# A change to a kernel

A Trainium2 kernel in raw Bass. Each change is traced through the code before it is run; then its result is given, and at the end why.

## The inputs

From the reference program:

~~~python
kernel_name = 'mk_seq_postln_d2_jaxref_r8_3b80ca'
~~~

The reference program's inputs, by name, type and shape:

~~~text
L0_attn_x: float32 [1, 1024, 256]
L0_attn_z: float32 [4, 256, 256]
L0_attn_W_bc: float32 [128, 256]
L0_attn_W_dt: float32 [256, 64]
L0_attn_b_dt: float32 [256]
L0_attn_A_log: float32 [256, 32]
L0_attn_D_param: float32 [256]
L0_ffn_wq_gate: int32 [704, 256]
L0_ffn_s_gate: float32 [704]
L0_ffn_wq_up: int32 [704, 256]
L0_ffn_s_up: float32 [704]
L0_ffn_wq_down: int32 [256, 704]
L0_ffn_s_down: float32 [256]
L1_attn_W_in_states: float32 [512, 256]
L1_attn_W_in_gates: float32 [512, 256]
L1_attn_conv_w: float32 [512, 4]
L1_attn_conv_b: float32 [512]
L1_attn_W_dt: float32 [128, 512]
L1_attn_W_b: float32 [16, 512]
L1_attn_W_c: float32 [16, 512]
L1_attn_W_dtproj: float32 [512, 128]
L1_attn_b_dtproj: float32 [512]
L1_attn_A_log: float32 [512, 16]
L1_attn_D: float32 [512]
L1_attn_W_out: float32 [256, 512]
L1_ffn_ln1_w: float32 [256]
L1_ffn_ln2_w: float32 [256]
L1_ffn_wq: float32 [256, 2048]
L1_ffn_wk: float32 [256, 2048]
L1_ffn_wv: float32 [256, 2048]
L1_ffn_wo: float32 [2048, 256]
L1_ffn_gate_w: float32 [16, 256]
L1_ffn_eg_w: float32 [16, 176, 256]
L1_ffn_eu_w: float32 [16, 176, 256]
L1_ffn_ed_w: float32 [16, 256, 176]
L1_ffn_sg_w: float32 [352, 256]
L1_ffn_su_w: float32 [352, 256]
L1_ffn_sd_w: float32 [256, 352]
~~~

## The kernel

This version passes the check below. Parts that the changes do not touch are left out, as marked.

~~~python
from collections import deque
from contextlib import ExitStack
from dataclasses import dataclass
from functools import partial
import numpy as np
import concourse.bass as bass
from concourse import mybir
ALU = mybir.AluOpType
ACT = mybir.ActivationFunctionType
AX = mybir.AxisListType
F32 = mybir.dt.float32
BF16 = mybir.dt.bfloat16
I32 = mybir.dt.int32
P = 128
TOKENS, DIM = 1024, 256
SIZES = (256, 256, 256, 256)
CHUNKS, LAST = len(SIZES), len(SIZES) - 1
START = [sum(SIZES[:c]) for c in range(CHUNKS)]
T, TB = max(SIZES), max(SIZES) // P
KD = DIM // P
# ... lines 21 to 23 left out
FT = -(-HIDDEN0 // P)
ZERO_POINT = 128.0
INNER1, STATE1, TAPS = 512, 16, 4
K1 = INNER1 // P
HALVES1 = K1 // 2
PAIR = 2
HEADS, HEAD = 16, 128
EXPERTS, TOPK, EXPERT_I, SHARED_I = 16, 6, 176, 352
MT = EXPERTS * EXPERT_I // P
# ... lines 33 to 36 left out
PARTS = 3
UNITS = (STATE0, STATE1 * HALVES1)
STATES = (STATE0, STATE1)
SCAN_BANKS, DRIVES, SLOTS, ROWS, PROBS = 3, 3, 3, 5, 4
WO_GROUP = 4
GROUPS = [list(range(i, min(i + 2, MT + ST))) for i in range(MT, MT + ST, 2)]
GROUPS += [list(range(i, min(i + 2, MT))) for i in range(0, MT, 2)]
N_GROUPS = len(GROUPS)
SHARED_GROUPS = -(-ST // 2)
# ... lines 46 to 48 left out
LENT = 2
# ... lines 50 to 52 left out
def last_in(slot):
    return GROUP_OF[max(range(slot, len(FETCHES), DEPTH))]
# ... lines 55 to 72 left out
SCORED = [(c, h, qb) for c in range(CHUNKS) for h in range(HEADS) for qb in range(blocks(c))]
PRODUCTS = [(c, h, j) for c in range(CHUNKS) for h in range(HEADS) for j in range(key_groups(c))]
class Signal:
    def __init__(self, sem, per, step=1):
        self.sem, self.per, self.step = sem, per, step
    def at(self, c, i=-1):
        return (c * self.per + (i if i >= 0 else self.per + i) + 1) * self.step
class Order:
    def __init__(self, sem):
        self.sem, self.count = sem, 0
# ... lines 83 to 88 left out
    def wait_ge(self, signal, c, i=-1):
        self.wait_value(signal.sem, signal.at(c, i))
# ... lines 91 to 93 left out
            self.engine.wait_ge(sem, value)
class Idle:
# ... lines 96 to 102 stand in the diff
    fetch_head = rms_square = rms_mean = rms_scale = rms_turn = residual = place = make_v = make_qk = nothing
    score = invert = turn = apply = even_out = turn_out = project_out = nothing
    fetch_expert = store = route = route_rank = route_pick = turn_weights = up_gate = up = weigh_up = down = nothing
    finish_sum = finish = nothing
# ... lines 107 to 109 left out
class Stage:
    run: partial
    parts: tuple
    after: tuple = ()
    gives: tuple = ()
    bank: tuple = ()
    among: tuple = WORK
    until: tuple = ()
    lag: float = 0.2
    user: tuple = ()
    holder: tuple = ()
# ... lines 121 to 131 left out
DMA = "sp", 0.3
TABLE = 1.3
class Lane:
    def __init__(self, stages, bonus=0.0, window=12):
        self.stages, self.bonus, self.window = stages, bonus, window
        self.queue, self.over = deque(), False
    def candidates(self):
        while len(self.queue) < self.window and not self.over:
            stage = next(self.stages, "over")
            if stage == "over":
                self.over = True
            elif stage is None:
                break
            else:
                self.queue.append([stage, 0, 0.0])
        blocked = set()
        for entry in self.queue:
            stage, i, _ = entry
            if stage.parts[i][0] not in blocked:
                yield entry
            blocked.update(engine for engine, _ in stage.parts[i:])
    def emitted(self, entry, over):
        entry[1] += 1
        entry[2] = over
        if entry[1] == len(entry[0].parts):
            self.queue.remove(entry)
class Units:
    def __init__(self, p, reached):
        self.p, self.reached, self.order, self.next = p, reached, [], [(0, 0), (0, 0)]
    def lanes(self):
        return [Lane(self.fetches(), 1.0, 1), Lane(self.decays(), 0.9), Lane(self.drives()), Lane(self.scans()),
                Lane(self.weighs(), 0.15), Lane(self.carries(), 1.0), Lane(self.adds()), Lane(self.skips(), 0.5)]
# ... lines 164 to 249 left out
    def adds(self):
        for unit in self.each():
# ... lines 252 to 259 left out
                            ("y", 0, layer + half))
            elif c == 0:
# ... lines 262 to 269 stand in the diff
    def skips(self):
        for unit in self.each():
# ... lines 272 to 279 left out
class Chain:
    def __init__(self, p):
        self.p = p
    def lanes(self):
        return [Lane(self.first(), 1.0, 8), Lane(self.second(), 1.5, 16)]
    def softplus(self, c, g, given, use):
        p, size, layer = self.p, SIZES[c], min(g, 1)
        yield Stage(partial(p.softplus_abs, c, g), (act(size, size),), (given,), (("abs", c, g),),
                    user=("softplus", c, g))
        yield Stage(partial(p.softplus_x, c, g), (dve(size, size),), (("abs", c, g),),
# ... lines 290 to 303 stand in the diff
                        until=("read", "dt", c))
            yield from self.softplus(c, 0, ("dt", c), ("dt", c))
    def normalize(self, c, j):
# ... lines 307 to 310 left out
        after = (("out", c - 2),) if j == 2 and c > 1 else ()
# ... lines 312 to 321 left out
        size, n = SIZES[c], blocks(c)
# ... lines 323 to 339 left out
        for kt in range(K1 + 1):
# ... lines 341 to 355 left out
    def behind(self, c):
        p = self.p
        size, n = SIZES[c], blocks(c)
# ... lines 359 to 362 left out
        yield Stage(partial(p.to_tokens, c, 2), (pe_turn(2 * n),), (("s2", c),),
                    (("tok", c, 2), ("scratch", "y", c)), ("tok", c, 2), until=("normed", c, 2))
        yield from self.normalize(c, 2)
    def second(self):
# ... lines 367 to 375 stand in the diff
    def lanes(self):
        return [Lane(self.into_heads(), 0.4, 8), Lane(self.projections(), 0.4, 8), Lane(self.scores(), 0.5, 6),
                Lane(self.products(), 0.6, 8), Lane(self.results(), 0.7, 8), Lane(self.experts(), 0.3, 2),
                Lane(self.routing(), 0.8, 8), Lane(self.hidden(), 0.5, 6), Lane(self.weighed(), 0.6, 4),
                Lane(self.sums(), 0.7, 6)]
    def rms(self, c, r, given):
        p, size, n = self.p, SIZES[c], blocks(c)
# ... lines 383 to 386 left out
        free = ()
        if c:
            free = (("raised", c - 1, N_GROUPS - 1),) if r else (("qk_mm", c - 1, HEADS - 1), ("v_mm", c - 1, HEADS - 1))
        yield Stage(partial(p.rms_turn, c, r), (pe_turn(2 * n), act(size + 90, size + 90)),
                    (("scaled", c, r), *free), (("hT", c, r), ("hn", c, r)), ("rms", c, r))
    def into_heads(self):
        p = self.p
        for c in range(CHUNKS):
            for h in range(HEADS):
# ... lines 396 to 402 stand in the diff
                if c:
                    yield Stage(partial(p.place, c, h), (DMA,), self.kv_free(c, h), (("past", c, h),), lag=4.0)
    def kv_free(self, c, h):
        bc, bh = divmod(c * HEADS + h - 3, HEADS)
        free = (("av", bc, bh),) if bc >= 0 else ()
# ... lines 408 to 410 left out
    def past(self, c, h):
        return (("past", c, h),) if c else ()
    def projections(self):
        p = self.p
        for c in range(CHUNKS):
            size, n = SIZES[c], blocks(c)
            for h in range(HEADS):
# ... lines 418 to 420 left out
                bc, bh = divmod(c * HEADS + h - 2, HEADS)
                if bc >= 0:
                    given += (("scored", bc, bh),)
                yield Stage(partial(p.make_qk, c, h), (pe(*[size] * 4), act(size, size)), given,
                            (("qk", c, h), ("qk_mm", c, h)), ("qk", c, h))
    def scores(self):
# ... lines 427 to 433 stand in the diff
            if bc >= 0:
                after += (("evened", bc, bh),)
# ... lines 436 to 439 left out
    def products(self):
        p = self.p
        def turn(i):
# ... lines 443 to 445 left out
            after = (("probs", c, h, blocks(c) - 1),)
# ... lines 447 to 460 left out
        for i, (c, h, j) in enumerate(PRODUCTS):
            first = c and (h, j) == (0, 0)
# ... lines 463 to 468 left out
    def results(self):
        p = self.p
        for c in range(CHUNKS):
            n, size = blocks(c), SIZES[c]
            for h in range(HEADS):
                yield Stage(partial(p.invert, c, h), (dve(2),), (("probs", c, h, n - 1),), (("inverse", c, h),))
                bc, bh = divmod(c * HEADS + h - 2, HEADS)
                free = (("aoT", bc, bh),) if bc >= 0 else ()
                yield Stage(partial(p.even_out, c, h), (act(*[HEAD + 100] * n),),
                            (("av", c, h), ("inverse", c, h), *free), (("evened", c, h),))
                bc, bh = divmod(c * HEADS + h - 4, HEADS)
                free = (("x4", bc, bh // WO_GROUP),) if bc >= 0 else ()
                yield Stage(partial(p.turn_out, c, h), (pe_turn(n), act(size)), (("evened", c, h), *free),
                            (("aoT", c, h),), ("out", c, h))
                if h % WO_GROUP == WO_GROUP - 1:
# ... lines 484 to 490 stand in the diff
            for n in range(len(FETCHES)):
                i = n % DEPTH
# ... lines 493 to 499 stand in the diff
                    after = (("qk_mm", c, HEADS - 4 + LENT), ("v_mm", c, HEADS - 4 + LENT))
                yield Stage(partial(p.fetch_expert, c, n), (DMA,), after, (("expert", c, n),), lag=4.5)
# ... lines 502 to 514 left out
    def hidden(self):
        p = self.p
        for c in range(CHUNKS):
            for g, tiles in enumerate(GROUPS):
                width = len(tiles) * SIZES[c]
                free = (("down", c, g - 3),) if g >= 3 else ()
# ... lines 521 to 532 left out
    def sums(self):
        p = self.p
        for c in range(CHUNKS):
            n = blocks(c)
            for g, tiles in enumerate(GROUPS):
                done = "raised" if g < SHARED_GROUPS else "weighted"
                yield Stage(partial(p.down, c, g), (pe(*[DIM] * len(tiles) * n),), ((done, c, g),),
                            (("down", c, g),), ("acc", c) if g == 0 else (), until=("moe", c) if g == 0 else ())
            yield Stage(partial(p.finish_sum, c), (("dve", 1.0 + 0.85 * n), POOL_POWER),
# ... lines 542 to 554 stand in the diff
    while True:
        best = None
        for lane in lanes:
            for entry in lane.candidates():
                stage, i, ready = entry
                engine, us = stage.parts[i]
# ... lines 561 to 586 left out
        engine, us = stage.parts[i]
# ... lines 588 to 641 left out
def build_program(nc, d, out):
    ctx = ExitStack()
    with ctx:
        def sb(name, shape, dt=F32):
            return ctx.enter_context(nc.sbuf_tensor(name, shape, dt))
        def many(name, n, shape, dt=F32):
            return [sb(f"{name}{i}", shape, dt) for i in range(n)]
        def semaphore(name):
            return ctx.enter_context(nc.semaphore(name))
        def signal(name, per, step=1):
            return Signal(semaphore(name), per, step)
# ... lines 653 to 664 left out
        ident_b = sb("ident_b", [P, P], BF16)
        mask_b = sb("mask_b", [P, P], BF16)
        earlier = sb("earlier", [P, EXPERTS * EXPERTS], BF16)
        spread_b = sb("spread_b", [PARTS * EXPERTS, MT * P], BF16)
# ... lines 669 to 671 left out
        d0_plus1 = sb("d0_plus1", [P, KD])
# ... lines 673 to 677 left out
        wq_gate = sb("wq_gate", [P, KD, HIDDEN0], I32)
        wq_up = sb("wq_up", [P, KD, HIDDEN0], I32)
        wq_down = sb("wq_down", [P, FT, DIM], I32)
        w_in1 = sb("w_in1", [P, KD, 2 * INNER1])
        w_x1 = sb("w_x1", [P, K1, P + 2 * STATE1])
        w_dtproj = sb("w_dtproj", [P, INNER1])
        w_out1 = sb("w_out1", [P, K1, DIM])
        w_router = sb("w_router", [P, KD, EXPERTS])
        w_gate0, w_up0, w_down0 = (w[:, :, :].bitcast(F32) for w in (wq_gate, wq_up, wq_down))
        h_end = [sb("h_end0", [P, STATE0, KD]), sb("h_end1", [P, STATE1, K1])]
        a_rate = [a0, a1]
# ... lines 689 to 709 stand in the diff
        xn = s
        x3 = many("x3", 2, [P, TB, DIM])
        hn = sb("hn", [P, TB, DIM])
        hTs = many("hT", 2, [P, KD, T])
        x4 = sb("x4", [P, TB, DIM])
        stats_b = many("stats_b", 3, [P, TB, 10])
        w_o = sb("w_o", [P, HEADS, DIM])
# ... lines 717 to 744 left out
        first_in = semaphore("first_in")
        ffn_in = semaphore("ffn_in")
        mamba_in = semaphore("mamba_in")
        moe_in = semaphore("moe_in")
        FIRST_IN, FFN_IN, MAMBA_IN, MOE_IN = 4 * 16, 3 * 16, 4 * 16, 6 * 16
        zeroed = Signal(semaphore("zeroed"), 5)
        a_raised = Signal(semaphore("a_raised"), 2)
        a_ready = Signal(semaphore("a_ready"), 3)
        halved = Signal(semaphore("halved"), 3)
        adjusted = Signal(semaphore("weights_adjusted"), 4)
        rows_in = [semaphore(f"rows_in{i}") for i in range(len(rows))]
        decayed = semaphore("decayed")
        driven = semaphore("driven")
        scanned = semaphore("scanned")
        weighed = semaphore("weighed")
        carried = semaphore("carried")
        added = semaphore("added")
        summed = semaphore("summed")
        skipped0 = signal("skipped0", KD)
        skipped1 = signal("skipped1", K1)
        x0_in = signal("x0_in", 1, 16)
        dbc_mm = signal("dbc_mm", 1)
        dbc_ready = signal("dbc_ready", 1)
        rows_stored = [signal("rows0_stored", 2, 16), signal("rows1_stored", 2, 16)]
        dt_mm = signal("dt_mm", 1)
        sp_abs = [signal("softplus0_abs", 2), signal("softplus1_abs", 4)]
# ... lines 771 to 774 left out
        w_ready = [signal("w0_ready", 1), signal("w1_ready", 2)]
        tok_mm = signal("to_tokens_mm", 3)
# ... lines 777 to 790 left out
        gate_tanh = signal("gate_tanh", 2)
        gate_ready = signal("gate_ready", 2)
# ... lines 793 to 799 stand in the diff
        delta_mm = signal("delta_mm", 2)
        y_gated = signal("y_gated", 1)
# ... lines 802 to 811 left out
        kv_in = [semaphore(f"kv_in{i}") for i in range(len(kv))]
        kv_stored = [signal(f"kv_stored{i}", HEADS // 2, 16) for i in range(2)]
        qk_mm = signal("qk_mm", HEADS)
        q_ready = signal("q_ready", HEADS)
        k_ready = signal("k_ready", HEADS)
        v_mm = signal("v_mm", HEADS)
        v_ready = signal("v_ready", HEADS)
        score_mm = semaphore("score_mm")
        neg_max = semaphore("neg_max")
        exped = semaphore("exped")
        inverted = signal("inverted", HEADS)
        turn_mm = semaphore("turn_mm")
        pt_scalar = semaphore("pt_moved_scalar")
        pt_vector = semaphore("pt_moved_vector")
# ... lines 826 to 851 left out
        def wait_unit(e, sem, c, layer, k=-1):
            if c >= 0:
                e.wait_value(sem, plan.unit[c, layer, k if k >= 0 else UNITS[layer] + k] + 1)
# ... lines 855 to 860 left out
        def wait_slot_free(e, c, layer, k):
            before = plan.unit[c, layer, k] - len(state)
            if before >= 0:
                bc, bl, bk = plan.order[before]
                if bc == 0:
                    e.wait_value(summed, plan.sum_of[bc, bl, bk] + 1)
                else:
                    e.wait_value(added, plan.add_of[bc, bl, bk + (bk % STATES[bl] == 0)] + 1)
# ... lines 869 to 873 left out
                e.wait_value(added, plan.add_of[c, layer, k] + 1)
# ... lines 875 to 883 stand in the diff
            at = plan.users.index(user)
# ... lines 885 to 889 left out
            elif kind == "y":
                e.wait_ge(tok_mm, which[0], 2)
# ... lines 892 to 927 left out
        def wait_kv_free(e, c, h):
# ... lines 929 to 934 left out
            if bh == HEADS - 1:
                for i in KV_HALVES:
                    e.wait_ge(moe_down, bc, last_in(i))
        def wait_probs_free(e, c, h, qb):
            u = scores(c, h, qb) - 1 - len(probs)
            if u >= 0:
                bc, bh, _ = SCORED[u]
                e.wait_value(turn_mm, turns(bc, bh, key_groups(bc) - 1))
# ... lines 943 to 953 left out
        def by_tile(t, size):
            return t.rearrange("p (a b) -> p a b", b=size)
        class Sync(Idle):
            engine = "sp"
            def __init__(self, e):
                self.e, self.dma = e, e.engine.dma_start
            def begin(self):
                for tile, name in ((cols[:, :], "cols"), (w_bc0[:, :, :], "w_bc0"), (w_dt0[:, :], "w_dt0"),
# ... lines 962 to 984 stand in the diff
                e.wait_ge(rows_stored[layer], c)
                src = bc_of(layer, c)[part_of(layer, k)[1]].partition_broadcast(P)
                self.dma(rows[g % len(rows)][:, :, 0:SIZES[c]], src).then_inc(rows_in[g % len(rows)], 16)
            def fetch_head(self, c, h):
                e = self.e
                bc, bh = divmod(head(c, h) - 4, HEADS)
                if bc >= 0:
                    e.wait_ge(qk_mm, bc, bh)
                    e.wait_ge(v_mm, bc, bh)
                if h == LENT:
                    e.wait_ge(moe_down, c - 1, last_in(HEAD_SLOT))
                self.dma(head_w[h % 4][:, :], d["w_head"][h]).then_inc(head_in[h % 4].sem, 16)
            def place(self, c, h):
# ... lines 998 to 1002 left out
                self.dma(kv[kv_slot(c, h)][:, :, 0:START[c]],
                         kv_dram[h, :, :, 0:START[c]]).then_inc(kv_in[kv_slot(c, h)], 16)
            def fetch_expert(self, c, n):
# ... lines 1006 to 1008 left out
                elif i in OWN:
                    e.wait_ge(moe_down, c - 1, last_in(i))
# ... lines 1011 to 1028 left out
        class Tensor(Idle):
# ... lines 1030 to 1038 left out
            def take(self, use, signal_, c, n=-1):
                return self.take_bank(plan.bank[use], signal_.sem, signal_.at(c, n))
# ... lines 1041 to 1050 left out
            def add_up(self, g, c, layer, k):
# ... lines 1052 to 1059 left out
                to = sum_of(c, layer, half)
                for i in range(PAIR):
                    done = self.matmul(to[:, i, :], ident[:, :], tiles[:, i, :], start=n == 0 and i == 0,
                                       stop=n == STATES[layer] - 1, skip_group_check=True)
                done.then_inc(summed, 1)
            def dbc(self, c):
# ... lines 1066 to 1072 stand in the diff
                size = SIZES[c]
                self.e.wait_ge(dbc_ready, c)
                b = self.take(("dt", c), sp_x[0], c)
                for k in range(KD):
                    mm = self.project(b[:, k * size:(k + 1) * size], [w_dt0[:, k * P:(k + 1) * P]],
                                      [dbc[0:RANK0, 0:size]])
                mm.then_inc(dt_mm.sem, 1)
# ... lines 1080 to 1086 stand in the diff
                size = SIZES[c]
                self.e.wait_ge(normed, c, j)
                b = self.take(("ch", c, j), xT_ready, c, j)
                self.turned(b, [(k * size + tb * P, xn[:, tb * DIM + k * P:tb * DIM + (k + 1) * P])
                                for k in range(KD) for tb in range(blocks(c))]).then_inc(ch_mm.sem, 1)
            def ffn_up(self, c, i):
                e, n, size = self.e, min(P, HIDDEN0 - i * P), SIZES[c]
                e.wait_ge(xT_ready, c, 0)
                e.wait_ge(adjusted, 0, 2)
# ... lines 1096 to 1295 left out
        class Scalar(Idle):
# ... lines 1297 to 1299 left out
            def begin(self):
                self.e.wait_value(first_in, FIRST_IN)
                for tile, name, n in ((a0, "A_log0", STATE0), (a1, "A_log1", STATE1)):
                    at, size = COLS[name]
                    self.activation(tile[:, :, :], cols[:, at:at + size].rearrange("p (k n) -> p k n", n=n),
                                    ACT.Exp).then_inc(a_raised.sem, 1)
            def decay(self, g, c, layer, k):
# ... lines 1307 to 1309 left out
                before = g - len(scan_bank)
                if before >= 0:
# ... lines 1312 to 1314 left out
                    else:
                        e.wait_value(weighed, before + 1)
# ... lines 1317 to 1323 stand in the diff
                if c == LAST:
                    return
# ... lines 1326 to 1330 left out
            def dbc(self, c):
# ... lines 1332 to 1335 left out
                self.activation(dbc[:, 0:size], bank_of("dbc", c)[:, 0:size], ACT.Copy).then_inc(dbc_ready.sem, 1)
                e.wait_ge(dbc_ready, c)
# ... lines 1338 to 1340 left out
            def softplus_abs(self, c, g):
# ... lines 1342 to 1352 left out
            def softplus_log(self, c, g):
# ... lines 1354 to 1356 left out
                self.activation(es, es, ACT.Exp, scale=-1.0).then_inc(sp_exp[layer].sem, 1)
# ... lines 1358 to 1371 left out
                                scale=half_b1[0:n, i:i + 1]).then_inc(ffn_tanh.sem, 1)
            def hs(self, c, g):
# ... lines 1374 to 1387 stand in the diff
                e, size = self.e, SIZES[c]
                b = bank_of("x", c)
# ... lines 1390 to 1398 left out
            def gate(self, c, g):
# ... lines 1400 to 1403 left out
                                by_tile(bank_of("gate", c, g)[:, 0:2 * size], size), ACT.Tanh,
# ... lines 1405 to 1509 left out
        class Vector(Idle):
# ... lines 1511 to 1535 left out
            def chore(self, i):
                e = self.e
                if i < 3:
                    e.wait_value(ffn_in, FFN_IN)
                    weight = (wq_gate, wq_up, wq_down)[i]
                    self.ts(weight[:, :, :].bitcast(F32), weight[:, :, :], -ZERO_POINT, None,
                            ALU.add).then_inc(adjusted.sem, 1)
                elif i == 3:
                    e.wait_value(mamba_in, MAMBA_IN)
                    self.ts(w_x1[:, :, :], w_x1[:, :, :], 0.5, None, ALU.mult).then_inc(adjusted.sem, 1)
            def scan(self, i, g, c, layer, k):
                e, size, (half, n) = self.e, SIZES[c], part_of(layer, k)
                kt = PAIR * half + i
                if i == 0:
                    e.wait_value(decayed, g + 1)
                    e.wait_value(driven, g + 1)
# ... lines 1552 to 1554 left out
                done = e.engine.tensor_tensor_scan(states, states, drive[g % len(drive)][:, i, 0:size],
                                                   h_end[layer][:, n, kt:kt + 1], ALU.mult, ALU.add)
                if i == PAIR - 1:
                    done.then_inc(scanned, 1)
            def weigh(self, g, c, layer, k):
# ... lines 1560 to 1563 left out
                self.tt(slot_of(c, layer, k), by_tile(unit_bank(g, size), size), rows_of(g, c, 1),
                        ALU.mult).then_inc(weighed, 1)
            def skip0(self, c):
                e, y, size = self.e, sum_of(c, 0, 0), SIZES[c]
# ... lines 1568 to 1574 stand in the diff
                wait_sum(e, c, 1, half)
                e.wait_ge(halved, 0, 0)
                for i in range(PAIR):
                    kt = PAIR * half + i
                    self.stt(hs[:, kt, 0:size], hs[:, kt, 0:size], half_d1[:, kt:kt + 1], y[:, i, :], ALU.mult,
                             ALU.add).then_inc(skipped1.sem, 1)
            def softplus_x(self, c, g):
# ... lines 1582 to 1588 left out
                            ALU.max).then_inc(sp_x[layer].sem, 1)
            def softplus_sum(self, c, g):
# ... lines 1591 to 1597 stand in the diff
                e.wait_ge(sp_ln[layer], c, half)
                self.settle()
                self.tt(ls, ls, cs, ALU.min).then_inc(*self.order.tick())
                self.settle()
                self.tt(cs, es, cs, ALU.subtract).then_inc(*self.order.tick())
                e.wait_ge(sp_x[layer], c, 2 * half + 1)
# ... lines 1604 to 1611 stand in the diff
                    e.wait_ge(hs_ready, c)
                    self.stt(to_w, hs[:, 2 * half:2 * half + 2, 0:size], 0.5, to, ALU.mult,
# ... lines 1614 to 1620 stand in the diff
                self.settle()
                for tb in range(len(x)):
# ... lines 1623 to 1625 left out
            def scaled(self, to, x, st):
                for tb, (t, tokens) in enumerate(zip(to, x)):
                    done = self.ts(t, tokens, st[:, tb, 6:7], st[:, tb, 9:10], ALU.subtract, ALU.mult)
# ... lines 1629 to 1631 left out
            def norm_stats(self, c, j):
                self.e.wait_ge(tok_mm, c, j)
                self.statistics(self.tokens(c, j), stats[(3 * c + j) % 2]).then_inc(var_ready.sem, 1)
            def norm_scale(self, c, j):
                e, st, x = self.e, stats[(3 * c + j) % 2], self.tokens(c, j)
                e.wait_ge(rstd, c, j)
                if j < 2:
                    if j == 0:
                        wait_scratch(e, "ffn", c)
                    to = [xn[:, tb * DIM:(tb + 1) * DIM] for tb in range(blocks(c))]
                else:
                    e.wait_ge(moe_added, c - 2)
                    to = [x3[c % 2][:, tb, :] for tb in range(blocks(c))]
                self.scaled(to, x, st).then_inc(normed.sem, 1)
            def ffn_up(self, c, i):
                e, n, size = self.e, min(P, HIDDEN0 - i * P), SIZES[c]
                b, to = bank_of("ffn", c, i), hid[0:n, i, 0:size]
                e.wait_ge(ffn_tanh, c, i)
                self.stt(to, to, 1.0, b[0:n, 0:size], ALU.add, ALU.mult).then_inc(ffn_gated.sem, 1)
                e.wait_ge(halved, 0)
                e.wait_ge(ffn_gated, c, i)
                self.stt(to, b[0:n, size:2 * size], gate_up[0:n, i:i + 1], to, ALU.mult,
                         ALU.mult).then_inc(hid_ready.sem, 1)
            def ffn_down(self, c):
# ... lines 1656 to 1658 left out
                for k in range(KD):
                    done = self.stt(s[:, k * size:(k + 1) * size], b[:, k * size:(k + 1) * size], col("s_down", k),
                                    xT[0][:, k, 0:size], ALU.mult, ALU.add)
                done.then_inc(ffn_added.sem, 1)
            def conv_taps(self, c, kt):
                e, size = self.e, SIZES[c]
                e.wait_ge(y_mm, c - 1)
                e.wait_ge(hs_in, c, kt // 2)
                self.ts(hs[:, kt, 0:size], pad_hs[:, kt, 0:size], col("conv_w", kt * TAPS), col("conv_b", kt),
                        ALU.mult, ALU.add).then_inc(*self.order.tick())
                for j in range(1, TAPS):
                    self.settle()
# ... lines 1671 to 1683 stand in the diff
                e.wait_ge(gate_tanh, c, g)
                self.stt(to, to, 1.0, by_tile(bank_of("gate", c, g)[:, 0:2 * size], size), ALU.add,
                         ALU.mult).then_inc(gate_ready.sem, 1)
            def gate_y(self, c):
# ... lines 1688 to 1690 left out
                self.stt(hs[:, :, 0:size], gate[:, :, 0:size], 0.5, hs[:, :, 0:size], ALU.mult,
                         ALU.mult).then_inc(y_gated.sem, 1)
# ... lines 1693 to 1698 left out
            def rms_mean(self, c, r):
                e, st, n = self.e, stats_b[r], blocks(c)
                e.wait_ge(squared[r], c)
                self.ts(st[:, 0:n, 1], st[:, 0:n, 0], 1.0 / DIM, RMS_EPS, ALU.mult, ALU.add).then_inc(mean_sq[r].sem, 1)
            def rms_scale(self, c, r):
# ... lines 1704 to 1707 left out
                done.then_inc(rms_scaled[r].sem, 1)
# ... lines 1709 to 1817 left out
            def weigh_up(self, c, g):
# ... lines 1819 to 1824 left out
                self.tt(to, to, bank_of("moe_weigh", c, g)[:, 0:upto], ALU.mult).then_inc(moe_weighed.sem, 1)
            def finish_sum(self, c):
# ... lines 1827 to 1832 left out
                self.statistics([x4[:, tb, :] for tb in range(n)], st).then_inc(final_var.sem, 1)
# ... lines 1834 to 1839 left out
        class Pool(Idle):
            engine = "pool"
            def __init__(self, e):
                self.e, self.tt = e, e.engine.tensor_tensor
            def drive(self, g, c, layer, k):
                e, size, (half, _) = self.e, SIZES[c], part_of(layer, k)
# ... lines 1846 to 1852 stand in the diff
                if c == 0 or n == 0:
                    return
                e.wait_value(weighed, g + 1)
                to = sum_of(c, layer, half)
                if n > 1:
                    e.wait_value(added, plan.add_of[c, layer, k - 1] + 1)
                    so_far = to
# ... lines 1860 to 1866 stand in the diff
                        e.wait_ge(skipped1, c - 1)
                self.tt(to, so_far, slot_of(c, layer, k), ALU.add).then_inc(added, 1)
            def to_power(self, st, to, of, n):
                return self.tt(st[:, 0:n, to], st[:, 0:n, of], neg_half[:, 0:n], ALU.pow)
# ... lines 1871 to 1886 left out
        vector = Vector(Stream(nc.vector), Order(semaphore("vector_order")))
# ... lines 1888 to 1936 left out
    earlier = np.tile((e[None, :] < e[:, None]).astype(np.float32).reshape(1, -1), (P, 1))
    arrays = {
        "x0T": tiles_of(a["L0_attn_x"][0].T),
# ... lines 1940 to 1942 left out
        "wq_gate": tiles_of(a["L0_ffn_wq_gate"].T),
        "wq_up": tiles_of(a["L0_ffn_wq_up"].T),
        "wq_down": tiles_of(a["L0_ffn_wq_down"].T),
        "w_in1": tiles_of(np.concatenate([a["L1_attn_W_in_states"], a["L1_attn_W_in_gates"]]).T),
        "w_x1": tiles_of(np.concatenate([a["L1_attn_W_dt"], a["L1_attn_W_b"], a["L1_attn_W_c"]]).T),
        "w_dtproj": a["L1_attn_W_dtproj"].T,
        "w_out1": tiles_of(a["L1_attn_W_out"].T),
        "w_router": tiles_of(a["L1_ffn_gate_w"].T),
        "w_head": qkv,
        "w_o": tiles_of(a["L1_ffn_wo"]),
# ... lines 1953 to 1967 left out
~~~

## The check

Each version is built for the chip and then run in the instruction-level simulator with its race detector on. The run must end, and the outputs must be finite and agree with the reference within bounds. A version can fail by a data race, a semaphore race, a deadlock, NaN or inf, wrong values, a read of memory that it has not written, or a refusal by the build. The simulator fills memory that was never written with NaN and refuses most reads of bytes that still belong to an earlier tile. The race detector takes semaphore waits and drains, with what follows from them, as order. Queue order serves between TensorE's matmuls and transposes, except in the row-tile case below; on another engine it does not order a compute instruction's write after an earlier compute instruction's read, whatever the distance. It also counts as data races, when nothing orders them, two engines on one PSUM bank and 32-partition quadrant, reads included; two matmuls from different row tiles of one tiling mode into one bank and quadrant; and two Pool instructions in which different Q7 cores both read or both write the same 16 partitions, the cores being counted from each operand's start partition. A wait on an engine's compute instruction covers its earlier compute instructions. Most reads of SBUF or PSUM bytes last written under another tensor's name are refused, padding included.

## Change 1, to the kernel above

~~~diff
--- before.py
+++ after.py
@@ -96,7 +96,7 @@
     engine = None
     def nothing(self, *_):
         pass
-    load_x = dbc = project_dt = softplus_abs = softplus_x = softplus_log = softplus_sum = chore = nothing
+    load = load_x = dbc = project_dt = softplus_abs = softplus_x = softplus_log = softplus_sum = chore = nothing
     fetch = decay = drive = scan = weigh = carry = add_up = skip0 = skip1 = nothing
     to_tokens = norm_stats = norm_scale = to_channels = ffn_up = ffn_down = hs = nothing
     conv_taps = conv_silu = x_proj = project_delta = gate = gate_y = project_y = nothing
@@ -262,8 +262,8 @@
                 yield Stage(run, (pe(size, size),), (("weigh", g),), (("add", g),))
             elif n:
                 after = [("weigh", g)]
-                if n == 1 and layer == 0 and c > 1:
-                    after.append(("tok", c - 2, 0))
+                if n == 1 and layer == 0:
+                    after.append(("tok", c - 1, 0))
                 elif n == 1 and layer == 1 and (half or c > 1):
                     after.append(("y", c, 1) if half else ("y", c - 1, 2))
                 yield Stage(run, (pool(PAIR * size),), tuple(after), (("add", g),))
@@ -290,14 +290,15 @@
                     (("x", c, g), ("read", *use)))
         yield Stage(partial(p.softplus_log, c, g), (("act", 2 * TABLE + act(2 * size, 2 * size)[1]),),
                     (("abs", c, g),), (("log", c, g),))
-        before = (("decays", c - 1, layer), ("drives", c - 1, layer)) if c else ()
+        b = c - 1 if layer else c - 2
+        before = (("decays", b, layer), ("drives", b, layer)) if b >= 0 else ()
         yield Stage(partial(p.softplus_sum, c, g), (dve(size, *[2 * size] * 5),),
                     (("log", c, g), ("x", c, g), *before), (("delta", c, g), ("scratch", "softplus", c, g)))
     def first(self):
         p = self.p
         for c in range(CHUNKS):
             size = SIZES[c]
-            yield Stage(partial(p.load_x, c), (DMA,), (("y", c - 1, 0),) if c else (), (("x0", c),), lag=4.0)
+            yield Stage(partial(p.load_x, c), (DMA,), (("y", c - 2, 0),) if c > 1 else (), (("x0", c),), lag=4.0)
             yield Stage(partial(p.dbc, c), (pe(size, size), act(size)), (("x0", c), ("first",)),
                         (("dbc", c), ("rows0", c)), ("dbc", c))
             yield Stage(partial(p.project_dt, c), (pe(size, size),), (("dbc", c),), (("dt", c),), ("dt", c),
@@ -367,9 +368,16 @@
         for c in range(CHUNKS):
             yield from self.between(c)
             yield from self.behind(c)
+LOADS = ("wq_gate", "wq_up", "wq_down", "w_in1", "w_x1", "w_dtproj", "w_out1", "w_router", "earlier", "mask_b",
+         "ident_b", "spread_b", "w_o")
+FFN_LOADS, MAMBA_LOADS = 3, 7
+def load_lane(p):
+    for i in range(len(LOADS)):
+        yield Stage(partial(p.load, i), (DMA,), (("scan", i + 1),), (("in", i),), lag=6.0)
 def chore_lane(p):
     for i, us in enumerate((1.8, 1.0, 1.2, 0.5)):
-        yield Stage(partial(p.chore, i), (("dve", us),), (("loaded", i),), (("adjusted", i),))
+        yield Stage(partial(p.chore, i), (("dve", us),), (("in", (FFN_LOADS if i < 3 else MAMBA_LOADS) - 1),),
+                    (("adjusted", i),))
 class Attention:
     def __init__(self, p):
         self.p = p
@@ -396,7 +404,7 @@
                 if h == 0:
                     yield from self.rms(c, 0, ("x3", c))
                 bc, bh = divmod(c * HEADS + h - 4, HEADS)
-                after = (("qk_mm", bc, bh), ("v_mm", bc, bh)) if bc >= 0 else ()
+                after = (("qk_mm", bc, bh), ("v_mm", bc, bh)) if bc >= 0 else (("scan", UNITS[0] - 1),)
                 if c and h == LENT:
                     after += (("down", c - 1, last_in(HEAD_SLOT)),)
                 yield Stage(partial(p.fetch_head, c, h), (DMA,), after, (("head_w", c, h),), lag=4.0)
@@ -427,7 +435,7 @@
         p = self.p
         for u, (c, h, qb) in enumerate(SCORED):
             seen, n = keys(c, qb), blocks(c)
-            after = (("qk", c, h), ("loaded", 4), *self.past(c, h))
+            after = (("qk", c, h), ("in", len(LOADS) - 1), *self.past(c, h))
             if u >= PROBS:
                 after += (("turned", *SCORED[u - PROBS][0:2]),)
             bc, bh = divmod(c * HEADS + h - 4, HEADS)
@@ -484,7 +492,7 @@
                     g = h // WO_GROUP
                     free = (("out", c - 1),) if c and g == 0 else ()
                     yield Stage(partial(p.project_out, c, g), (pe(*[DIM] * WO_GROUP * n), dve(n * DIM)),
-                                (("aoT", c, h), ("loaded", 4), *free), (("x4", c, g),), ("wo", c, g))
+                                (("aoT", c, h), ("in", len(LOADS) - 1), *free), (("x4", c, g),), ("wo", c, g))
     def experts(self):
         p = self.p
         for c in range(CHUNKS):
@@ -493,7 +501,7 @@
                 if n >= DEPTH:
                     after = (("down", c, GROUP_OF[n - DEPTH]),)
                 elif i in OWN:
-                    after = (("down", c - 1, last_in(i)),) if c else ()
+                    after = (("down", c - 1, last_in(i)),) if c else (("scan", UNITS[0] - 1),)
                 elif i in KV_HALVES:
                     after = (("av", c, HEADS - 1),)
                 else:
@@ -542,13 +550,12 @@
                         (("down", c, N_GROUPS - 1), ("residual", c)), (("moe", c), ("out_rstd", c)))
             yield Stage(partial(p.finish, c), (dve(*[DIM] * n),), (("out_rstd", c),), (("out", c),), holder=(c, 2))
             yield Stage(partial(p.store, c), (DMA,), (("out", c),), (("hn", c, 2),), lag=4.0)
-LOADED = {("first",): 9.0, ("loaded", 0): 20.0, ("loaded", 1): 22.0, ("loaded", 2): 24.0, ("loaded", 3): 30.0,
-          ("loaded", 4): 40.0}
+LOADED = {("first",): 5.5}
 def weave(p):
     reached, bank, busy_until = dict(LOADED), {}, dict.fromkeys(range(5), 0.0)
     held, scans_over, users, scratch_free, holders, hn_free, clock = {}, False, [], 0.0, [], 0.0, dict.fromkeys(("pe", "dve", "act", "pool", "sp"), 0.0)
     units = Units(p, reached)
-    lanes = [*Chain(p).lanes(), Lane(chore_lane(p), 0.5), *units.lanes(), *Attention(p).lanes()]
+    lanes = [*Chain(p).lanes(), Lane(load_lane(p), 0.5), Lane(chore_lane(p), 0.5), *units.lanes(), *Attention(p).lanes()]
     def places(stage):
         choices = stage.among + (WIDE_SCANS if stage.among == WIDE else SCANS)
         return [choice for choice in choices if all(b in busy_until for b in choice)]
@@ -689,21 +696,21 @@
         def col(name, i=0, rows=P):
             at, _ = COLS[name]
             return cols[0:rows, at + i:at + i + 1]
-        x0 = sb("x0T", [P, KD, T])
+        x0s = many("x0T", 2, [P, KD, T])
         dbc = sb("dbcT", [P, T])
-        delta = [sb("delta0T", [P, KD, T]), sb("delta1T", [P, K1, T])]
-        w = [sb("w0T", [P, KD, T]), sb("w1T", [P, K1, T])]
+        delta0s, delta1 = many("delta0T", 2, [P, KD, T]), sb("delta1T", [P, K1, T])
+        w0s, w1 = many("w0T", 2, [P, KD, T]), sb("w1T", [P, K1, T])
         hid = sb("hiddenT", [P, FT, T])
         pad_hs = sb("pad_hs", [P, K1, T + TAPS - 1])
         hs = sb("hsT", [P, K1, T])
-        gate = sb("gateT", [P, K1, T])
+        gate = pad_hs[:, :, TAPS - 1:]
         time_step = sb("time_stepT", [P, T])
         bc1 = sb("bc1T", [2 * STATE1, T])
         s = sb("sT", [P, KD * T])
         xT = many("xT", 2, [P, KD, T])
         drive = many("drive", DRIVES, [P, PAIR, T])
         state = many("state", SLOTS, [P, PAIR, T])
-        sum0 = many("sum0_", 2, [P, PAIR, T])
+        sum0 = sb("sum0", [P, PAIR, T])
         sum1 = sb("sum1", [P, PAIR, T])
         rows = many("bc_rows", ROWS, [P, 2, T])
         stats = many("stats", 2, [P, TB, 10])
@@ -793,7 +800,7 @@
         conv_done = signal("conv_done", K1)
         conv_tanh = signal("conv_tanh", K1)
         hs_ready = signal("hs_ready", K1)
-        pad_ready = signal("pad_ready", 1)
+        pad_ready = signal("pad_ready", K1)
         x_mm = signal("x_proj_mm", 1)
         bc_ready = signal("bc_ready", 1)
         ts_ready = signal("time_step_ready", 1)
@@ -875,9 +882,13 @@
         def sum_of(c, layer, half):
             if c == 0:
                 return bank_of("sum", layer, half)[:, 0:PAIR * SIZES[0]].rearrange("p (a b) -> p a b", a=PAIR)
-            return (sum1 if layer else sum0[c % 2])[:, :, 0:SIZES[c]]
+            return (sum1 if layer else sum0)[:, :, 0:SIZES[c]]
         def wait_rows(e, g):
             e.wait_value(rows_in[g % len(rows)], (g // len(rows) + 1) * 16)
+        def delta_of(layer, c):
+            return delta1 if layer else delta0s[c % 2]
+        def w_of(layer, c):
+            return w1 if layer else w0s[c % 2]
         def rows_of(g, c, which):
             return rows[g % len(rows)][:, which:which + 1, 0:SIZES[c]].to_broadcast([P, PAIR, SIZES[c]])
         def wait_scratch(e, *user):
@@ -962,23 +973,22 @@
                                    (ident[:, :], "ident")):
                     self.dma(tile, d[name]).then_inc(first_in, 16)
             def load_x(self, c):
-                e = self.e
-                e.wait_ge(skipped0, c - 1)
+                e, x0 = self.e, x0s[c % 2]
+                e.wait_ge(skipped0, c - 2)
                 self.dma(x0[:, :, 0:SIZES[c]], d["x0T"][:, :, START[c]:START[c] + SIZES[c]]).then_inc(x0_in.sem, 16)
-                if c == 0:
-                    self.dma(wq_gate[:, :, :], d["wq_gate"]).then_inc(ffn_in, 16)
-                    self.dma(wq_up[:, :, :], d["wq_up"]).then_inc(ffn_in, 16)
-                    self.dma(wq_down[:, :, :], d["wq_down"]).then_inc(ffn_in, 16)
-                    self.dma(w_in1[:, :, :], d["w_in1"]).then_inc(mamba_in, 16)
-                    self.dma(w_x1[:, :, :], d["w_x1"]).then_inc(mamba_in, 16)
-                    self.dma(w_dtproj[:, :], d["w_dtproj"]).then_inc(mamba_in, 16)
-                    self.dma(w_out1[:, :, :], d["w_out1"]).then_inc(mamba_in, 16)
-                    self.dma(w_o[:, :, :], d["w_o"]).then_inc(moe_in, 16)
-                    self.dma(w_router[:, :, :], d["w_router"]).then_inc(moe_in, 16)
-                    self.dma(earlier[:, :].bitcast(I32), d["earlier"]).then_inc(moe_in, 16)
-                    self.dma(mask_b[:, :].bitcast(I32), d["mask_b"]).then_inc(moe_in, 16)
-                    self.dma(ident_b[:, :].bitcast(I32), d["ident_b"]).then_inc(moe_in, 16)
-                    self.dma(spread_b[:, :].bitcast(I32), d["spread_b"]).then_inc(moe_in, 16)
+            def load(self, i):
+                name = LOADS[i]
+                whole = {"wq_gate": wq_gate, "wq_up": wq_up, "wq_down": wq_down, "w_in1": w_in1, "w_x1": w_x1,
+                         "w_out1": w_out1, "w_router": w_router, "w_o": w_o}
+                words = {"earlier": earlier, "mask_b": mask_b, "ident_b": ident_b, "spread_b": spread_b}
+                if name in whole:
+                    to = whole[name][:, :, :]
+                elif name in words:
+                    to = words[name][:, :].bitcast(I32)
+                else:
+                    to = w_dtproj[:, :]
+                loaded = ffn_in if i < FFN_LOADS else mamba_in if i < MAMBA_LOADS else moe_in
+                self.dma(to, d[name]).then_inc(loaded, 16)
             def fetch(self, g, c, layer, k):
                 e = self.e
                 e.wait_value(weighed, g - len(rows) + 1)
@@ -1066,7 +1076,7 @@
                 e, size = self.e, SIZES[c]
                 e.wait_value(first_in, FIRST_IN)
                 e.wait_ge(x0_in, c)
-                b = self.take(("dbc", c), dbc_ready, c)
+                b, x0 = self.take(("dbc", c), dbc_ready, c), x0s[c % 2]
                 self.project(b[:, 0:size], [w_bc0[:, k, :] for k in range(KD)],
                              [x0[:, k, 0:size] for k in range(KD)]).then_inc(dbc_mm.sem, 1)
             def project_dt(self, c):
@@ -1080,7 +1090,7 @@
             def to_tokens(self, c, j):
                 self.e.wait_ge((skipped0, ffn_added, mamba_added)[j], c)
                 b = self.take(("tok", c, j), normed, c, j)
-                src = by_tile(s[:, 0:KD * SIZES[c]], SIZES[c]) if j else sum0[c % 2][:, :, 0:SIZES[c]]
+                src = by_tile(s[:, 0:KD * SIZES[c]], SIZES[c]) if j else sum0[:, :, 0:SIZES[c]]
                 self.turned(b, [(tb * DIM + k * P, src[:, k, tb * P:(tb + 1) * P])
                                 for tb in range(blocks(c)) for k in range(KD)]).then_inc(tok_mm.sem, 1)
             def to_channels(self, c, j):
@@ -1317,7 +1327,7 @@
                 to = unit_bank(g, size)
                 for i in range(PAIR):
                     kt = PAIR * half + i
-                    done = self.activation(to[:, i * size:(i + 1) * size], delta[layer][:, kt, 0:size], ACT.Exp,
+                    done = self.activation(to[:, i * size:(i + 1) * size], delta_of(layer, c)[:, kt, 0:size], ACT.Exp,
                                            scale=a_rate[layer][:, kt, n:n + 1])
                 done.then_inc(decayed, 1)
             def carry(self, g, c, layer, k):
@@ -1374,14 +1384,14 @@
                 e, size = self.e, SIZES[c]
                 e.wait_ge(hs_mm, c, g)
                 e.wait_ge(pad_ready, c - 1)
+                e.wait_ge(y_gated, c - 1)
                 if c == 0:
                     e.wait_ge(zeroed, 0)
                 self.activation(pad_hs[:, 2 * g:2 * g + 2, TAPS - 1:TAPS - 1 + size],
                                 by_tile(bank_of("hs", c, g)[:, 0:2 * size], size), ACT.Copy).then_inc(hs_in.sem, 1)
             def conv_silu(self, c, kt):
                 e, size = self.e, SIZES[c]
-                e.wait_ge(y_gated, c - 1)
-                e.wait_ge(conv_done, c, kt)
+                e.wait_ge(pad_ready, c, kt)
                 self.activation(gate[:, kt, 0:size], hs[:, kt, 0:size], ACT.Tanh,
                                 scale=0.5).then_inc(conv_tanh.sem, 1)
             def x_proj(self, c):
@@ -1568,7 +1578,7 @@
                 wait_sum(e, c, 0, 0)
                 e.wait_ge(a_ready, 0)
                 for k in range(KD):
-                    self.stt(sum0[c % 2][:, k, 0:size], x0[:, k, 0:size], d0_plus1[:, k:k + 1], y[:, k, :],
+                    self.stt(sum0[:, k, 0:size], x0s[c % 2][:, k, 0:size], d0_plus1[:, k:k + 1], y[:, k, :],
                              ALU.mult, ALU.add).then_inc(skipped0.sem, 1)
             def skip1(self, c, half):
                 e, y, size = self.e, sum_of(c, 1, half), SIZES[c]
@@ -1591,7 +1601,7 @@
                 e, size, layer, half = self.e, SIZES[c], min(g, 1), max(g - 1, 0)
                 xs, es, ls = (hid[:, 2 * i:2 * i + 2, 0:size] for i in range(3))
                 cs = by_tile(s[:, 0:KD * size], size)
-                to, to_w = (t[layer][:, 2 * half:2 * half + 2, 0:size] for t in (delta, w))
+                to, to_w = (t(layer, c)[:, 2 * half:2 * half + 2, 0:size] for t in (delta_of, w_of))
                 e.wait_ge(sp_exp[layer], c, half)
                 self.settle()
                 self.ts(cs, es, 1.0, -1.0, ALU.add, ALU.add).then_inc(*self.order.tick())
@@ -1604,8 +1614,8 @@
                 self.settle()
                 self.tt(cs, cs, xs, ALU.add).then_inc(*self.order.tick())
                 self.settle()
-                wait_unit(e, decayed, c - 1, layer)
-                wait_unit(e, driven, c - 1, layer)
+                wait_unit(e, decayed, c - 1 if layer else c - 2, layer)
+                wait_unit(e, driven, c - 1 if layer else c - 2, layer)
                 self.tt(to, cs, ls, ALU.add).then_inc(delta_ready[layer].sem, 1)
                 e.wait_ge(delta_ready[layer], c, half)
                 if layer:
@@ -1614,7 +1624,7 @@
                              ALU.mult).then_inc(w_ready[1].sem, 1)
                 else:
                     e.wait_ge(x0_in, c)
-                    self.tt(to_w, to, x0[:, :, 0:size], ALU.mult).then_inc(w_ready[0].sem, 1)
+                    self.tt(to_w, to, x0s[c % 2][:, :, 0:size], ALU.mult).then_inc(w_ready[0].sem, 1)
             def statistics(self, x, st):
                 for tb, tokens in enumerate(x):
                     self.e.engine.bn_stats(st[:, tb, 0:6], tokens).then_inc(*self.order.tick())
@@ -1671,13 +1681,13 @@
                     done = self.stt(hs[:, kt, 0:size], pad_hs[:, kt, j:j + size], col("conv_w", kt * TAPS + j),
                                     hs[:, kt, 0:size], ALU.mult, ALU.add)
                     done.then_inc(*(self.order.tick() if j < TAPS - 1 else (conv_done.sem, 1)))
+                e.wait_ge(conv_done, c, kt)
+                self.copy(pad_hs[:, kt, 0:TAPS - 1], pad_hs[:, kt, size:size + TAPS - 1]).then_inc(pad_ready.sem, 1)
             def conv_silu(self, c, kt):
                 e, size = self.e, SIZES[c]
                 e.wait_ge(conv_tanh, c, kt)
                 self.stt(hs[:, kt, 0:size], gate[:, kt, 0:size], 1.0, hs[:, kt, 0:size], ALU.add,
                          ALU.mult).then_inc(hs_ready.sem, 1)
-                if kt == K1 - 1:
-                    self.copy(pad_hs[:, :, 0:TAPS - 1], pad_hs[:, :, size:size + TAPS - 1]).then_inc(pad_ready.sem, 1)
             def gate(self, c, g):
                 e, size = self.e, SIZES[c]
                 to = gate[:, 2 * g:2 * g + 2, 0:size]
@@ -1846,7 +1856,7 @@
                 e.wait_ge(w_ready[layer], c, half)
                 wait_rows(e, g)
                 e.wait_value(scanned, g - len(drive) + 1)
-                self.tt(drive[g % len(drive)][:, :, 0:size], w[layer][:, PAIR * half:PAIR * (half + 1), 0:size],
+                self.tt(drive[g % len(drive)][:, :, 0:size], w_of(layer, c)[:, PAIR * half:PAIR * (half + 1), 0:size],
                         rows_of(g, c, 0), ALU.mult).then_inc(driven, 1)
             def add_up(self, g, c, layer, k):
                 e, (half, n) = self.e, part_of(layer, k)
@@ -1860,7 +1870,7 @@
                 else:
                     so_far = slot_of(c, layer, k - 1)
                     if layer == 0:
-                        e.wait_ge(tok_mm, c - 2, 0)
+                        e.wait_ge(tok_mm, c - 1, 0)
                     elif half:
                         e.wait_ge(skipped1, c, PAIR - 1)
                     else:
~~~

### Trace

1. Hunks in order.
- `load` becomes an Idle no-op name.
- Stage for `add_up`: n == 1, layer 0 now comes after `("tok", c - 1, 0)`.
- Stage for `softplus_sum`: layer 0 looks back to c-2. Stage for `load_x`: looks back to `("y", c - 2, 0)` and only for c > 1.
- New `LOADS` and `load_lane`; the chores, scores, `project_out`, `fetch_head` and `fetch_expert` stages take new planning keys; `LOADED` shrinks.
- Buffers: `x0s`, `delta0s` and `w0s` become pairs; `gate` becomes a view of `pad_hs`; `sum0` becomes single.
- `pad_ready` goes from 1 to K1 per chunk.
- Helpers `delta_of` and `w_of`.
- Sync `load_x` waits on `skipped0` of c-2; the weight DMAs move to `load`.
- Tensor `dbc` and `to_tokens`, Scalar `decay`, Vector `skip0` and `softplus_sum`, and Pool `drive` take the new buffers.
- Scalar `hs` gains a `y_gated` wait; Scalar `conv_silu` waits on `pad_ready` instead of `y_gated` and `conv_done`.
- The pad copy moves from `conv_silu` to the end of `conv_taps`.
- Pool `add_up` waits for `tok_mm, c - 1, 0`.

2. Space. Per partition, x0, delta0 and w0 each grow by 2*256*4 = 2048 bytes, 6144 in all. `gate` frees 4*256*4 = 4096 and one sum0 frees 2048, 6144 in all. The net is zero.

3. `sum0` single. `skip0(0)` writes sum0 from the PSUM sum, and `to_tokens(0, 0)` reads it. In chunk 1 the first write is `add_up` with n = 1, which executes `e.wait_ge(tok_mm, c - 1, 0)`, that is tok_mm >= 1. The later adds chain through `added`. `skip0(1)` reads and writes in place after `wait_sum`, and `to_tokens(1, 0)` waits on `skipped0`. Chunk 3 waits for tok_mm at (2,0) = 2*3+1 = 7, which covers the PE reads. This closes.

4. `delta0s` and `w0s`. For c = 2, `softplus_sum` writes slot 0, last read by the decays (ACT) and drives (Pool) of chunk 0. `wait_unit(e, decayed, c - 1 if layer else c - 2, layer)` and its `driven` twin stand before the write of `to`. `to_w` follows them on the same engine. For c = 0 and 1 the chunk argument is negative, and `wait_unit` skips on `if c >= 0`. Layer 1 keeps c-1. This closes.

5. `gate` as `pad_hs[:, :, TAPS - 1:]`, shape [P, 4, 256], starting at byte 12, a multiple of 4. Does the tanh write of `conv_silu(c, kt)` into columns 3..258 overtake the taps or the pad copy? Both are DVE reads. The copy follows `e.wait_ge(conv_done, c, kt)` and increments `pad_ready`; ACT waits `pad_ready, c, kt`. That wait also covers the DVE write of `hs[:, kt]` that the dropped `conv_done` covered. The copy reads columns 256..258 and writes 0..2, with no overlap.

6. Does the next chunk's `hs` overwrite the gate while it is in use? `hs(c)` waits `y_gated, c - 1`, and `gate_y` is the last reader among the printed lines. For c = 0 that value is 0. `pad_ready, c - 1` at c = 1 is (0*4+3+1) = 4, which all four copies reach. The taps of c = 1 read columns 0..2 written by the copy: DVE waits `hs_in`, and ACT reached that after `pad_ready` 4, so the read is ordered. Chunk 0 columns come from `zeroed`. The lines of Scalar `gate` before its activation are left out, so its wait against the DVE read of `gate` in `conv_silu` cannot be quoted.

7. Could the new `y_gated` wait in `hs` block ACT for ever? The stages of `between` are left out. `Lane.candidates` keeps the order per engine inside a lane, and `second` yields `behind(c)` before `between(c+1)`. If the PE part of hs stands in that lane, it follows the PE work of `behind(c)`, which needs y_gated. No cycle is visible.

8. Weight loads. `ffn_in` gets indices 0..2 (48), `mamba_in` 3..6 (64) and `moe_in` 7..12 (96), equal to the three totals. The printed consumers of `ffn_in` and `mamba_in` wait for the whole total, so the order in which the DMAs land is immaterial. The names map to the three-index tiles, the bitcast tiles and the 2-D `w_dtproj`. This closes.

9. `x0s` data reuse. `load_x(2)` waits `skipped0` of chunk 0 (value 2). `skip0(0)` comes after the `w0` multiply on DVE and, through delta and the decays, after the PE read in `dbc(0)`. The buffer itself is safe. Negative waits such as -2 for c = 0 are of the same kind as `wait_value(weighed, g - len(rows) + 1)` at g = 0, which is -4, so `wait_value` must accept them.

10. The `x0_in` semaphore. `x0_in = signal("x0_in", 1, 16)` is unchanged and is one semaphore for all chunks. `load_x(0)` adds 16 and `load_x(1)` adds 16. `dbc(0)` on PE waits `x0_in` >= 16. What separates the two DMAs? Formerly it was `skipped0, c - 1`: load 1 waited for skip0(0), which followed the x0_in wait of chunk 0. Now c - 2 = -1 gives (-1*2+1+1) = 0, which is no wait.

11. Can another SP wait stand between them? Lane `first` holds load_x, dbc, project_dt and four softplus stages, seven for chunk 0. `load_x(1)` is the eighth, inside window 8, with `()` as its after. Once load_x(0) is emitted, no earlier entry of that lane has an "sp" part, so load_x(1) is a candidate at 0.3. Its SP rivals need more: a fetch needs rows0, which follows x0 with lag 4.0 and dbc, while `load_lane` needs ("scan", 1) and fetch_head ("scan", 31). The selection lines are left out, but nothing else on SP is ready, so load_x(1) very likely follows load_x(0) at once.

12. What happens with both in flight? The Trainium skill's DMA page says that a DMA raises its semaphore by single increments from up to 16 engines, that completion is not FIFO per issuing engine, and that two DMAs in flight on one semaphore can satisfy a wait for the first before it has landed. So the wait for 16 in `dbc(0)` can be met by increments of either load. `rows_in` and `head_in` have one semaphore per slot; `x0_in` did not follow its buffer.

13. Weighing. The `sum0`, delta, w and printed pad/gate accesses close, and the space is unchanged. The one fault found is `x0_in`, shared by two unordered DMAs with a wait at the middle value 16. It comes at the very start, in `dbc(0)`. The same condition leaves the read of `x0s[0]` unproven, but its root is a wait that different increments can meet, so a semaphore race is the expected first report.

Verdict before the run: it fails with a semaphore race (chance of passing: 12 in 100).

### Result

The version failed with a semaphore race.

~~~text
SemaphoreRace: PE (I-1063) waits for semaphore $123 x0_in >= 16, which can be met by SP (I-53) (incremented it to 16) and also by SP (I-54) (incremented it to 32): on hardware the wait may pass after either.
~~~

## Trying a fix

Step 12 found it: x0_in reaches 16 by SP I-53, the load of chunk 0, or by I-54, the load of chunk 1, while PE I-1063 in dbc waits for 16. Each buffer needs its own semaphore, as with rows_in, counted by c // 2 at both printed waits.

~~~diff
--- before.py
+++ after.py
@@ -770,5 +770,5 @@
         skipped0 = signal("skipped0", KD)
         skipped1 = signal("skipped1", K1)
-        x0_in = signal("x0_in", 1, 16)
+        x0_in = [signal(f"x0_in{i}", 1, 16) for i in range(2)]
         dbc_mm = signal("dbc_mm", 1)
         dbc_ready = signal("dbc_ready", 1)
@@ -976,5 +976,6 @@
                 e, x0 = self.e, x0s[c % 2]
                 e.wait_ge(skipped0, c - 2)
-                self.dma(x0[:, :, 0:SIZES[c]], d["x0T"][:, :, START[c]:START[c] + SIZES[c]]).then_inc(x0_in.sem, 16)
+                self.dma(x0[:, :, 0:SIZES[c]],
+                         d["x0T"][:, :, START[c]:START[c] + SIZES[c]]).then_inc(x0_in[c % 2].sem, 16)
             def load(self, i):
                 name = LOADS[i]
@@ -1076,5 +1077,5 @@
                 e, size = self.e, SIZES[c]
                 e.wait_value(first_in, FIRST_IN)
-                e.wait_ge(x0_in, c)
+                e.wait_ge(x0_in[c % 2], c // 2)
                 b, x0 = self.take(("dbc", c), dbc_ready, c), x0s[c % 2]
                 self.project(b[:, 0:size], [w_bc0[:, k, :] for k in range(KD)],
@@ -1624,5 +1625,5 @@
                              ALU.mult).then_inc(w_ready[1].sem, 1)
                 else:
-                    e.wait_ge(x0_in, c)
+                    e.wait_ge(x0_in[c % 2], c // 2)
                     self.tt(to_w, to, x0s[c % 2][:, :, 0:size], ALU.mult).then_inc(w_ready[0].sem, 1)
             def statistics(self, x, st):
~~~

Chunks 0 and 2 raise one semaphore to 16 and 32, chunks 1 and 3 the other. The second load of each pair waits for skipped0 of c - 2, which follows both earlier waits, so neither can be met by it. One more semaphore is taken, and no memory. The risk is a left-out use of x0_in, or a left-out wait around dbc that relied on the later load and was hidden by this fault. Chance of passing: 77 in 100.

The patched version passed the check.

The run confirms that one semaphore per x0 buffer removes the race and that this check finds no further fault behind it; the patched version was not run on a chip. The patch cures the fault: each wait now counts only loads into its own buffer. It gives up no overlap and no part of the change, and takes one more semaphore. The hunks were not tested one by one, so none is proven alone.

## Why change 1 failed

The deciding rule is in the race message and in the Trainium skill's DMA page: two DMAs in flight on one semaphore can satisfy a wait before the first has landed, seen there on trn2 as stale reads. A chip could therefore read unlanded parts of `x0s[0]`.

Before the change, `e.wait_ge(skipped0, c - 1)` held each load until `skip0` of the chunk before, which comes after that chunk's waits on `x0_in`.

The trace in hindsight. The verdict was right. Steps 10 to 12 decided it: the threshold 0 for load 1, SP free to issue both, and a wait at the middle value 16. Step 6 left the wait of Scalar `gate` open on left-out lines, step 7 rested on the unseen stages of `between`, and step 11 called the back-to-back issue very likely with the selection lines left out. The message bears out step 11 in what matters: the second load's increment is ordered neither after the wait nor after the first load's increments. The patched version, which keeps the `gate` view and the `y_gated` wait, settles the doubts of steps 6 and 7 for the simulator.

To carry over. When a DMA-filled buffer is doubled and its reuse wait moves back from c - 1 to c - 2, check that its completion semaphore is split per buffer too, or that each load is still ordered after the wait for the load before it or after that load's completion. Otherwise two loads in flight can both meet the earlier wait.
